# A change to a kernel

A Trainium2 kernel in raw Bass. Each change is traced through the code before it is run; then its result is given, and at the end why.

## The inputs

From the reference program:

~~~python
kernel_name = 'mk_gnn_preln_d1_gnn_r8_b2c915'
_drawn_inputs = setup_inputs
def setup_inputs(seed: int=0):
    np.random.seed(seed)
    _w = jnp.asarray
    def _rec_inputs():
        import jax
        import jax.numpy as jnp
        _gk = jax.random.key(seed)
        x = -0.000202 + 1 * jax.random.normal(jax.random.fold_in(_gk, 1), (6250, 128), jnp.float32)
        src = jax.random.randint(jax.random.fold_in(_gk, 2), (100000,), 0, 6250, jnp.int32)
        dst = jax.random.randint(jax.random.fold_in(_gk, 3), (100000,), 0, 6250, jnp.int32)
        _o = jnp.argsort(dst, stable=True)
        src = src[_o]
        dst = dst[_o]
        edge_attr_128 = 9.41057e-06 + 1 * jax.random.normal(jax.random.fold_in(_gk, 11), (100000, 128), jnp.float32)
        return (x, src, dst, edge_attr_128)
    x, src, dst, edge_attr_128 = _rec_inputs()
    def _L0_gnn_setup():
        import jax, jax.numpy as jnp
        import numpy as np
        ALPHA = 0.2
        N_NODES = 6250
        N_EDGES = 200000
        IN_F = 128
        OUT_F = 128
        key = jax.random.key(seed)
        k1, k2, k3, k4, k5 = jax.random.split(key, 5)
        x = jax.random.normal(k1, (N_NODES, IN_F), dtype=jnp.float32)
        edge = jax.random.randint(k2, (2, N_EDGES), 0, N_NODES, dtype=jnp.int64)
        edge_embed = jax.random.normal(k3, (N_EDGES, OUT_F), dtype=jnp.float32)
        a = jax.random.normal(k4, (OUT_F, IN_F + OUT_F), dtype=jnp.float32) * (1.414 * np.sqrt(2.0 / (OUT_F + IN_F + OUT_F)))
        a_2 = jax.random.normal(k5, (1, OUT_F), dtype=jnp.float32) * (1.414 * np.sqrt(2.0 / (1 + OUT_F)))
        return {'x': x, 'edge': edge, 'edge_embed': edge_embed, 'a': a, 'a_2': a_2}
    _L0_gnn_all = _L0_gnn_setup()
    _L0_gnn_in = {k: v for k, v in _L0_gnn_all.items() if k in ('a', 'a_2')}
    del _L0_gnn_all
    return {'x': x, 'src': src, 'dst': dst, 'edge_attr_128': edge_attr_128, 'L0_gnn_a': _L0_gnn_in['a'], 'L0_gnn_a_2': _L0_gnn_in['a_2']}
def setup_inputs(seed=0):
    import zlib
    import numpy as np
    out = dict(_drawn_inputs(seed))
    spreads = {}
    factors = {}
    for name, (base, spread) in spreads.items():
        noise = np.random.default_rng([zlib.crc32(name.encode()), seed]).standard_normal(out[name].shape)
        drawn = base * np.exp(spread * noise) if base else spread * noise
        out[name] = jnp.asarray(drawn.astype(out[name].dtype))
    for name, factor in factors.items():
        out[name] = (out[name] * factor).astype(out[name].dtype)
    return out
~~~

## The kernel

This version passes the check below. Parts that the changes do not touch are left out, as marked.

~~~python
from contextlib import ExitStack
import numpy as np
import concourse.bass as bass
from concourse import mybir
ALU = mybir.AluOpType
ACT = mybir.ActivationFunctionType
F32 = mybir.dt.float32
BF16 = mybir.dt.bfloat16
I16 = mybir.dt.int16
I32 = mybir.dt.int32
U32 = mybir.dt.uint32
AX_X = mybir.AxisListType.X
ENGINE = mybir.EngineType
P = 128
NODES, EDGES, FEAT = 6250, 100000, 128
EPS = 1e-5
SLOPE = 0.2
TINY = 1e-12
WINDOWS = -(-NODES // P)
BUCKETS = WINDOWS + 1
LAST_ROWS = NODES - (WINDOWS - 1) * P
COLS = EDGES // P
TAIL = EDGES - COLS * P
GT = 8
RG = 7
RT = GT * RG
ROUNDS = -(-(COLS + 1) // RT)
TILES = ROUNDS * RT
GROUPS = ROUNDS * RG
LAST_FULL = COLS - (GROUPS - 1) * GT
CHUNKS = [7, 14, 32, 28, 12, 5]
assert sum(CHUNKS) == GROUPS and RT >= BUCKETS - 1
FIRST_GROUP = [sum(CHUNKS[:c]) for c in range(len(CHUNKS))]
END_GROUP = [sum(CHUNKS[:c + 1]) for c in range(len(CHUNKS))]
NSTEPS = [n + RG for n in CHUNKS]
FIRST_STEP = [sum(NSTEPS[:c]) for c in range(len(CHUNKS))]
STEPS = sum(NSTEPS)
UNITS = STEPS // RG
MAXT = max(CHUNKS) * GT
FULL = len(CHUNKS) - 2
STEP_MASK = (1 << 18) - GT * P
assert STEPS * GT * P <= STEP_MASK and STEPS % RG == 0
SLOTS = 2 * RG
ROW = FEAT + 4
PROB, PLACE = FEAT, FEAT + 1
SPAN = 9
RING = 56
ROWS = 64
SHIFT = 14
EXACT = 1 << 23
NW = 3
FIN_UNITS = -(-WINDOWS // NW)
ADD_LAG = 2
BACKS = RG
PER_BANK = 3
X_PART = 12
LAST_TILES = COLS + 1 - (GROUPS - 1) * GT
NO_CHECK = "the table's entries are clamped on chip"
FETCH = 5
AHEAD = 3
LEAD = RG - 2
PLACE_BUFS = 4
BLOCKS = -(-TILES // P)
PLAN = [
    ("stats",), ("hots", 0), ("dots", 0, 12), ("count", 0), ("dots", 12, 17), ("base", 0), ("dots", 17, WINDOWS), ("nodes",),
    ("feed", 0, 1), ("feed", 1, 5, "hots", 1), ("base", 1), ("feed", 6, 1), ("feed", 7, 6, "self"), ("table", 0),
    ("feed", 13, 7, "hots", 2), ("base", 2), ("feed", 20, 1), ("pairs", 0, 0, 14, 21, 4), ("feed", 29, 4), ("table", 1),
    ("pairs", 1, 0, 21, 33, 4), ("feed", 45, 7, "hots", 3), ("base", 3), ("feed", 52, 1), ("table", 2), ("feed", 53, 12),
    ("pairs", 2, 0, 28, 65, 3), ("feed", 77, 3, "hots", 4), ("base", 4), ("feed", 80, 1), ("table", 3),
    ("pairs", 2, 28, 35, 81, 3), ("pairs", 2, 35, 39, 84, 2), ("feed", 86, 3), ("feed", 89, 3, "hots", 5), ("base", 5),
    ("feed", 92, 1), ("table", 4), ("pairs", 3, 0, 14, 93, 1), ("pairs", 3, 14, 21, 95, 2), ("table", 5),
    ("pairs", 3, 21, 28, 97, 1), ("pairs", 3, 28, 35, 98, 0),
    ("pairs", 4, 0, 19, 98, 0), ("pairs", 5, 0, 12, 98, 0),
]
def ring_slot(g):
    return (g + SHIFT) % RING
def chunk_of(g):
    return max(c for c in range(len(CHUNKS)) if FIRST_GROUP[c] <= g)
def reads_before(g):
    n = 1
    for what, *at in PLAN:
        if what == "feed" and at[2:3] == ["hots"]:
            n += sum(at[0] + j < g for j in range(at[1]))
    return n
def parts_to(c):
    return sum(next((at[1] for what, *at in PLAN if what == "feed" and at[2:] == ["hots", d]), 1) for d in range(c))
def run_feeds(engine, g0, n, feed_group):
    hi = g0 + n - 1
    assert not any(g0 < g <= hi for g in FIRST_GROUP)
    if g0 < RG:
        for g in range(g0, hi):
            feed_group(g, chunk_of(g0))
    elif n > 2:
        with engine.Fori(g0, hi) as g:
            feed_group(g, chunk_of(g0))
    elif n == 2:
        feed_group(g0, chunk_of(g0))
    feed_group(hi, chunk_of(hi + 1))
def share(total, part, parts):
    return range(total * part // parts, total * (part + 1) // parts)
def stretches(c, s0, s1, g0, per):
    whole = (s1 - s0) // RG
    cuts = {0, whole}
    for r in range(whole):
        a, b = s0 + RG * r, s0 + RG * (r + 1)
        ends = b + FETCH > NSTEPS[c] or (c == 0 and a == 0) or c >= FULL
        if ends or any(per and g0 + per * r < g <= g0 + per * (r + 1) for g in [*FIRST_GROUP, GROUPS]):
            cuts |= {r, r + 1}
    cuts = sorted(cuts)
    return list(zip(cuts, cuts[1:])), whole
def run_pairs(engine, c, s0, s1, g0, per, step):
    after = {(j + 1) * RG // per - 1: j for j in range(per)}
    runs, whole = stretches(c, s0, s1, g0, per)
    for lo, hi in runs:
        def body(r):
            for j in range(RG):
                at = FIRST_STEP[c] + s0 + j
                which = s0 + RG * r + j, at % RG, r + at // RG, j < RG - 1
                if j in after:
                    step(c, *which, g0 + per * r + after[j], chunk_of(g0 + per * lo + after[j] + 1))
                else:
                    step(c, *which, None, None)
        if hi - lo == 1:
            body(lo)
        else:
            with engine.Fori(lo, hi) as r:
                body(r)
    left = s1 - s0 - RG * whole
    if left:
        after = {(j + 1) * left // per - 1: j for j in range(per)} if whole == 0 else {}
        for j in range(left):
            at = FIRST_STEP[c] + s0 + RG * whole + j
            which = s0 + RG * whole + j, at % RG, at // RG, j < left - 1
            g = g0 + after[j] if j in after else None
            step(c, *which, g, None if g is None else chunk_of(g + 1))
def dve_hots(c):
    return 6 if c >= FULL else 4
def hot_buffer(k):
    return 2 if k == RG - 1 else k % 2
def gnn_kernel(nc, x, src, edge_attr, a, a_2, out):
    ctx = ExitStack()
    with ctx:
        def sb(name, shape, dt):
            return ctx.enter_context(nc.sbuf_tensor(name, shape, dt))
        def sem(name):
            return ctx.enter_context(nc.semaphore(name))
        ordered = nc.dram_tensor("ordered_rows", [STEPS * GT * P, ROW], F32, kind="Internal").ap()
        self_part = nc.dram_tensor("self_part", [P, WINDOWS * ROW], F32, kind="Internal").ap()
        places = nc.dram_tensor("places", [TILES, P], BF16, kind="Internal").ap()
        feed = sb("feed", [P, SLOTS * GT * ROW], F32)
        back = sb("back", [P, BACKS * GT * ROW], F32)
        acc = sb("acc", [P, (BUCKETS + SPAN - 1) * ROW], F32)
        table = sb("table", [65, STEPS * GT], I32)
        hots = sb("hots", [P, 3 * GT, P], F32)
        place_rows = sb("place_rows", [P, PLACE_BUFS, GT * P], BF16)
        place_hot = sb("place_hot", [P, GT * P], BF16)
        score_parts = sb("score_parts", [P, 3, BUCKETS], BF16)
        score_rest = sb("score_rest", [P, BUCKETS], F32)
        place16 = sb("place16", [P, TILES], I16)
        bucket = sb("bucket", [P, TILES], BF16)
        dest = sb("dest", [P, SLOTS * GT], I32)
        junk = sb("junk", [P, GT, P], BF16)
        chosen = sb("chosen", [P, GT, BUCKETS + 1], F32)
        empty = sb("empty", [P, 1, GT * ROW], F32)
        lanes = sb("lanes", [P, P], BF16)
        node_w = sb("node_w", [P, FEAT], F32)
        A2T = sb("A2T", [P, FEAT], F32)
        A1w = sb("A1w", [P, FEAT], F32)
        ident = sb("ident", [P, P], F32)
        ident_bf = sb("ident_bf", [P, P], BF16)
        below = sb("below", [P, P], BF16)
        ones_bf = sb("ones_bf", [P, P], BF16)
        zeros = sb("zeros", [1, PER_BANK * (FEAT + 1)], BF16)
        lane = sb("lane", [P, 1], F32)
        bucket_no = sb("bucket_no", [P, BUCKETS], F32)
        row_parts = sb("row_parts", [P, GT, BUCKETS], F32)
        bits = sb("bits", [P, 4, GT], I32)
        started = sb("started", [BUCKETS, MAXT + RT], BF16)
        slide = sb("slide", [P, 2 * ROWS], BF16)
        pick = sb("pick", [ROWS, ROWS], BF16)
        earlier = sb("earlier", [ROWS, ROWS], F32)
        every = sb("every", [ROWS, ROWS], F32)
        group_rows = sb("group_rows", [ROWS, BUCKETS], F32)
        more_rows = sb("more_rows", [ROWS, BUCKETS], F32)
        base = sb("base", [ROWS, BUCKETS], F32)
        base_parts = sb("base_parts", [ROWS, 2, 2, BUCKETS], BF16)
        first_tile = sb("first_tile", [BUCKETS, 1], F32)
# ... lines 188 to 202 left out
        psum_set = sb("psum_set", [65, MAXT + RT + GT], I16)
# ... lines 204 to 210 left out
        FIN_SLOTS = -(-2 * WINDOWS * FEAT // (GT * BUCKETS))
        LAST_OVER = max(g for g in range(GROUPS) if ring_slot(g) < FIN_SLOTS)
        a_sb = hots[:, 14:16, :].rearrange("p c f -> p (c f)")
        a2_row = hots[0:1, 16, :]
        ones_row = hots[0:1, 17, :]
        a2_wide = hots[:, 18, :]
        place_bf = hots[:, 0:RG, :].bitcast(BF16).rearrange("p c f -> p (c f)")[:, 0:TILES]
        placeT = hots[:, 20:24, :].bitcast(BF16).rearrange("p c f -> p (c f)")[:, 0:BLOCKS * P]
        stats = feed[:, (SLOTS * GT - 3) * ROW:(SLOTS * GT - 3) * ROW + 6 * WINDOWS]
        psum = ctx.enter_context(nc.psum_tensor("psum", [P, 8 * 512], F32))
        psum_sets = psum[:, 0:6 * 512].rearrange("p (s b f) -> p s b f", s=2, b=3)
        SCORES = 6
        SPARE, FIRST_TILE = 400, 504
        PIECE = 13 * GT
        CONSTS, EDGE_W, NUMBERS, LANES, ZERO = 7, 0, FEAT, 192, 192 + P
        assert FEAT + BUCKETS <= LANES
        assert SPARE >= GT * BUCKETS and SPARE + PIECE <= FIRST_TILE and SPARE + 2 * BUCKETS <= FIRST_TILE and MAXT // GT < ROWS
        def pair_pieces(c):
            npairs = NSTEPS[c] * GT
            return [(lo, min(npairs, lo + PIECE)) for lo in range(0, npairs, PIECE)]
        def pieces_to(c):
            return sum(len(pair_pieces(d)) for d in range(c))
        def bank(b, lo, n, rows=P):
            return psum[0:rows, b * 512 + lo:b * 512 + lo + n]
        names = """a_loaded src_loaded pool_set released landed fed vec hots_made totals_done totals_read rows_known sums_done tiles_done bases_done rank_ready rank_picked rank_summed row_bits dest_done
            place16_done first_done started_done pairs_done table_done place_made placeT_done placeT_copied place_stored
# ... lines 237 to 250 left out
        place_sem = [sem(f"place{k}") for k in range(RG)]
        filled = [sem(f"filled{c}") for c in range(len(CHUNKS))]
        scattered = [sem(f"scattered{k}") for k in range(RG)]
        back_sem = [sem(f"back{k}") for k in range(RG)]
        feed_g = feed[:, :].rearrange("p (g r) -> p g r", r=GT * ROW)
        back_g = back[:, :].rearrange("p (g r) -> p g r", r=GT * ROW)
        edge_cols = edge_attr[0:COLS * P, :].rearrange("(p t) f -> p t f", t=COLS)
# ... lines 258 to 260 left out
        fin_x = ring[:, 0:2 * WINDOWS * FEAT].bitcast(F32).rearrange("p (w f) -> p w f", f=FEAT)
        own_rows = feed[:, 0:WINDOWS * FEAT].rearrange("p (w f) -> p w f", f=FEAT)
        assert WINDOWS * FEAT <= RG * GT * ROW and ROUNDS % 2 == 0
        last_T = hots[:, 0:2 * NW, :].rearrange("p (s k) f -> p s k f", s=2)
        def x_windows(dst):
            whole = x[0:(WINDOWS - 1) * P, :].rearrange("(w p) f -> p w f", p=P)
            parts = [(dst[:, w:w + X_PART, 0:FEAT], whole[:, w:w + X_PART, :]) for w in range(0, WINDOWS - 1, X_PART)]
            return parts + [(dst[0:LAST_ROWS, WINDOWS - 1, 0:FEAT], x[(WINDOWS - 1) * P:NODES, :])]
        PRODUCT, ADD = 32, 64
        LAST_WIN, LAST_OUT = (BUCKETS - 1) * ROW, 5 * 512 + (PER_BANK - 1) * (FEAT + 1)
        def load_values(engine, S, what, n, most):
            _, vals = nc.values_load_multi_w_load_instructions(
                table[what:what + 1, bass.ds(S * GT, n)], engines=[engine],
                min_val=0, max_val=most, skip_runtime_bounds_check_because=NO_CHECK)
            return [nc.s_assert_within(v, 0, most, skip_runtime_bounds_check_because=NO_CHECK) for v in vals]
        LAST = len(CHUNKS) - 1
        FINAL_LOADS = (WINDOWS - 1) // X_PART + 1 + 1
        FULL_STEP = FIRST_STEP[FULL]
        def aparts(c, S):
            return (S - FIRST_STEP[c]) * (GT - dve_hots(c)) + sum(NSTEPS[d] * (GT - dve_hots(d)) for d in range(c))
        def scatters(k, c):
            return GT * -(-(END_GROUP[c] - k) // RG) - (GT - LAST_TILES if c == LAST and k == RG - 1 else 0)
        def row_tags(slot):
            return feed_g[:, bass.ds(slot, 1), :].rearrange("p g (u r) -> p (g u) r", r=ROW)
        FILL_AHEAD, HEAD_FILLS = 8, 2
        fill_chunk = [max(c for c in range(len(CHUNKS)) if FIRST_STEP[c] <= RG * u) for u in range(UNITS)]
        fill_at = {(0, 3): 2, (0, 5): 3, (0, 6): 4, (1, 1): 5, (1, 3): 6, (1, 5): 7, (2, 0): 8, (2, 2): 9, (2, 4): 10}
        assert fill_chunk[HEAD_FILLS] == 1 and list(fill_at.values()) == list(range(HEAD_FILLS, 3 + FILL_AHEAD))
# ... lines 289 to 292 left out
        def _(sp):
            def load(g, slot, k):
                sp.dma_start(row_tags(slot)[:, :, 0:FEAT], edge_cols[:, bass.ds(g * GT, GT), :])\
                  .then_inc(load_sem[k], 16)
            def load_places(g, k):
                rows = places[bass.ds(g * GT, GT), :].rearrange("(a t) p -> a (t p)", a=1)
                sp.dma_start(place_rows[:, bass.ds(g % PLACE_BUFS, 1), :].rearrange("p a n -> p (a n)"),
                             rows.to_broadcast([P, GT * P])).then_inc(place_sem[k], 16)
# ... lines 301 to 308 left out
            def fill(r, c):
                sp.dma_start(ordered_g[bass.ds(r * RG, RG), :, :].rearrange("g p r -> p g r"),
                             empty[:, :, :].to_broadcast([P, RG, GT * ROW])).then_inc(filled[c], 16)
# ... lines 312 to 316 left out
            def announce(r, k):
                sp.wait_ge(load_sem[k], 16 * (r + 1))
                sp.wait_ge(place_sem[k], 16 * (r + 1))
                sp.sem_inc(landed, 1)
            def next_places(r, k):
                sp.wait_ge(place_hot_done, r * RG + k + AHEAD - PLACE_BUFS + 1)
                load_places(r * RG + k + AHEAD, (k + AHEAD) % RG)
# ... lines 324 to 335 left out
            def pass_ahead(r, k):
                r, k = r + (k + LEAD) // RG, (k + LEAD) % RG
                announce(r, k)
                if not isinstance(r, int) or r * RG + k + AHEAD < GROUPS:
                    next_places(r, k)
            def later_round(r):
                for k in range(RG):
                    if not isinstance(r, int):
                        if k == 0:
                            fill(r + FILL_AHEAD, c)
                    elif (r, k) in fill_at:
                        fill(fill_at[r, k], fill_chunk[fill_at[r, k]])
                    elif k == 0 and 3 <= r < UNITS - FILL_AHEAD:
                        fill(r + FILL_AHEAD, fill_chunk[r + FILL_AHEAD])
                    sp.wait_ge(scattered[k], 16 * GT * r)
                    load((r + 1) * RG + k, ((r + 1) % 2) * RG + k, k)
                    pass_ahead(r, k)
            for r in range(1, 3):
                later_round(r)
            for c in [*range(1, len(CHUNKS)), None]:
                rounds = [r for r in range(3, ROUNDS - 2) if (fill_chunk + [None] * FILL_AHEAD)[r + FILL_AHEAD] == c]
                if len(rounds) < 3 or c is None:
                    for r in rounds:
                        later_round(r)
                else:
                    with sp.Fori(rounds[0], rounds[-1] + 1) as r:
                        later_round(r)
# ... lines 363 to 368 left out
            for k in range(RG):
                sp.wait_ge(scattered[k], 16 * GT * r)
                slot = ((r + 1) % 2) * RG + k
                if k < RG - 1:
                    load((r + 1) * RG + k, slot, k)
                else:
                    last = feed_g[:, slot, :].rearrange("p (u r) -> p u r", r=ROW)
                    sp.dma_start(last[:, 0:LAST_FULL, 0:FEAT],
# ... lines 377 to 383 left out
            def start_chunk(c):
                for k in range(RG):
                    sp.wait_ge(scattered[k], 16 * scatters(k, c))
                for S in range(FIRST_STEP[c], FIRST_STEP[c] + FETCH):
                    k = S % RG
                    sp.wait_ge(step_done, S - RG + 1)
                    sp.dma_start(back_g[:, k:k + 1, :], ordered_g[bass.ds(S, 1), :, :].rearrange("g p r -> p g r")).then_inc(back_sem[k], 16)
# ... lines 391 to 395 left out
            for i in range(WINDOWS // RG):
                sp.wait_ge(result_done, RG * (i + 1))
                n = RG if i < WINDOWS // RG - 1 else RG - 1
                sp.dma_start(out_w[:, RG * i:RG * i + n, :], fin_x[:, RG * i:RG * i + n, :]).then_inc(stored, 16)
            sp.dma_start(out[(WINDOWS - 1) * P:NODES, :], fin_x[0:LAST_ROWS, WINDOWS - 1, :]).then_inc(stored, 16)
            sp.wait_ge(stored, 16 * (WINDOWS // RG + 1))
        @block.gpsimd
        def _(pool):
# ... lines 404 to 406 left out
            pool.memset(empty[:, :, :], 0.0).then_inc(pool_set, 1)
            pool.iota(bucket_no[:, :], [[1, BUCKETS]], base=0, channel_multiplier=0,
                      allow_small_or_imprecise_dtypes=True).then_inc(pool_set, 1)
            pool.iota(lane[:, :], [[1, 1]], base=0, channel_multiplier=1,
                      allow_small_or_imprecise_dtypes=True).then_inc(pool_set, 1)
            pool.memset(below[:, :], 1.0).then_inc(pool_set, 1)
# ... lines 413 to 421 left out
            pool.wait_ge(pool_set, 16)
            pool.affine_select(out=below[:, :], in_=below[:, :], compare_op=ALU.is_gt, fill=0.0, base=0,
                               pattern=[[1, P]], channel_multiplier=-1).then_inc(pool_set, 1)
            pool.affine_select(out=slide[:, :], in_=slide[:, :], compare_op=ALU.not_equal, fill=1.0, base=-ROWS,
                               pattern=[[1, 2 * ROWS]], channel_multiplier=0).then_inc(pool_set, 1)
            for m in (ident, ident_bf):
                pool.affine_select(out=m[:, :], in_=m[:, :], compare_op=ALU.not_equal, fill=1.0, base=0,
                                   pattern=[[-1, P]], channel_multiplier=1).then_inc(pool_set, 1)
            pool.iota(pair_no[:, :], [[1, MAXT + RT]], base=0, channel_multiplier=0,
                      allow_small_or_imprecise_dtypes=True).then_inc(pool_set, 1)
            pool.iota(psum_set[:, 0:(MAXT + RT) // (2 * GT) * 2 * GT], [[0, (MAXT + RT) // (2 * GT)], [3 * 512, 2], [0, GT]],
                      base=0, channel_multiplier=0, allow_small_or_imprecise_dtypes=True).then_inc(pool_set, 1)
            pool.iota(psum_set[:, (MAXT + RT) // (2 * GT) * 2 * GT:], [[3 * 512, (GT + (MAXT + RT) % (2 * GT)) // GT], [0, GT]],
                      base=0, channel_multiplier=0, allow_small_or_imprecise_dtypes=True).then_inc(pool_set, 1)
            tags = feed[:, :].rearrange("p (n r) -> p n r", r=ROW)
            pool.memset(tags[:, :, FEAT:ROW], 0.0).then_inc(pool_set, 1)
            pool.iota(lanes[:, :], [[1, P]], base=0, channel_multiplier=0,
                      allow_small_or_imprecise_dtypes=True).then_inc(pool_set, 1)
            pool.memset(pick[:, :], 0.0).then_inc(extra_set, 1)
            pool.memset(earlier[:, :], 1.0).then_inc(extra_set, 1)
            pool.memset(every[:, :], 1.0).then_inc(extra_set, 1)
            pool.wait_ge(extra_set, 3)
            pool.affine_select(out=pick[:, :], in_=pick[:, :], compare_op=ALU.not_equal, fill=1.0, base=0,
                               pattern=[[-1, ROWS]], channel_multiplier=1).then_inc(extra_set, 1)
            pool.affine_select(out=earlier[:, :], in_=earlier[:, :], compare_op=ALU.is_gt, fill=0.0, base=0,
                               pattern=[[1, ROWS]], channel_multiplier=-1).then_inc(extra_set, 1)
            pool.wait_ge(extra_set, 5)
            pool.affine_select(out=pick[:, :], in_=pick[:, :], compare_op=ALU.not_equal, fill=1.0, base=1 - ROWS,
                               pattern=[[0, ROWS]], channel_multiplier=1).then_inc(extra_set, 1)
            def scatter_round(r, parity):
                for k in range(RG):
# ... lines 453 to 461 left out
                    pool.sem_inc(released, 1)
                    for u in range(LAST_TILES if isinstance(r, int) and r == ROUNDS - 1 and k == RG - 1 else GT):
                        n = slot * GT + u
                        if first and u < GT - 1:
# ... lines 466 to 468 left out
                        pool.indirect_dma_start(
                            out=ordered, out_offset=bass.IndirectOffsetOnAxis(ap=dest[:, n:n + 1], axis=0),
                            in_=feed[:, n * ROW:(n + 1) * ROW], in_offset=None,
                        ).then_inc(scattered[k], 16)
            r = 0
            while r < ROUNDS:
# ... lines 475 to 477 left out
                if r % 2 == 0 and run >= 4:
# ... lines 479 to 481 left out
                    r += run // 2 * 2
                else:
                    scatter_round(r, r % 2)
                    r += 1
# ... lines 486 to 491 left out
        def _(act):
# ... lines 493 to 516 left out
            def fill(r):
                act.dma_start(ordered_g[r * RG:(r + 1) * RG, :, :].rearrange("g p r -> p g r"),
                              empty[:, :, :].to_broadcast([P, RG, GT * ROW])).then_inc(filled[fill_chunk[r]], 16)
            for r in range(HEAD_FILLS):
                fill(r)
            def node_relu():
                act.wait_ge(var_done, 1)
                act.activation(rstd[:, :], moments[:, :, 1], ACT.Sqrt, bias=eps_col[:, :]).then_inc(std_done, 1)
                for w in range(WINDOWS):
                    act.activation(acc[:, w * ROW:w * ROW + FEAT], acc[:, w * ROW:w * ROW + FEAT], ACT.Relu,
                                   bias=moments[:, w, 0:1]).then_inc(relu_done, 1)
            def windows_of(n):
                return slice(NW * n, min(WINDOWS, NW * n + NW))
            def save(n):
                at = windows_of(n)
                act.wait_ge(self_done, n + 1)
                act.copy(acc_w[:, at, 0:FEAT], bank(2 + n % 2, 0, (at.stop - at.start) * P).rearrange("p (k f) -> p k f", f=P))\
                   .then_inc(self_copied, 1)
# ... lines 535 to 563 left out
            def feed_group(g, c):
                if not isinstance(g, int) or g > 0:
                    scale_rows(g - 1)
                if isinstance(g, int) and g == GROUPS - 1:
                    scale_rows(g)
                if isinstance(g, int) and (0, g) in fill_at:
                    fill(fill_at[0, g])
            def read_back(S, k):
                act.dma_start(back_g[:, k:k + 1, :],
                              ordered_g[bass.ds(S, 1), :, :].rearrange("g p r -> p g r")).then_inc(back_sem[k], 16)
            def start_chunk(c):
                if 0 < c < LAST - 1:
                    act.wait_ge(step_done, FIRST_STEP[c] - RG + FETCH)
                for q in range(RG):
                    act.wait_ge(scattered[q], 16 * scatters(q, c))
                if c < LAST - 1:
                    for S in range(FIRST_STEP[c], FIRST_STEP[c] + FETCH):
                        read_back(S, S % RG)
            def step(c, s, k, turn):
                S = FIRST_STEP[c] + s
                if not isinstance(S, int) or S >= 2:
                    act.wait_ge(step_done, S - 1)
                if not isinstance(s, int) or s + FETCH < NSTEPS[c]:
                    read_back(S + FETCH, (k + FETCH) % RG)
                act.wait_ge(back_sem[k], 16 * (turn + 1))
                if isinstance(S, int) and S == 0:
                    act.wait_ge(self_saved, 16)
                if not isinstance(S, int) or S > 0:
                    act.wait_ge(act_hot, S)
                tags = back_g[:, k, :].rearrange("p (u r) -> p u r", r=ROW)
                n, mine = dve_hots(c), GT - dve_hots(c)
                for u in range(n, GT):
                    v = u - n
                    act.activation(apart[:, v * P:(v + 1) * P], lanes[:, :], ACT.Abs, bias=tags[:, u, PLACE:PLACE + 1],
                                   scale=-1.0).then_inc(apart_done, 1)
                act.wait_ge(apart_done, aparts(c, S) + mine)
                u0 = hot_buffer(k) * GT
                act.activation(hots[:, u0 + n:u0 + GT, :].rearrange("p u n -> p (u n)"), apart[:, 0:mine * P], ACT.Relu,
                               bias=1.0, scale=-1.0).then_inc(act_hot, 1)
                if c >= FULL and FULL_STEP + ADD_LAG <= S:
                    act.wait_ge(acc_done, S - ADD_LAG + 1)
                    act.copy(psum_sets[:, S % 2, 1:, 0:PER_BANK * (FEAT + 1)],
                             empty[:, 0, 0:2 * PER_BANK * (FEAT + 1)].rearrange("p (b f) -> p b f", b=2)).then_inc(rest_cleared, 1)
            def paired(c, s, k, turn, more, g, of):
                step(c, s, k, turn)
                if g is not None:
                    feed_group(g, of)
            for what, *at in PLAN:
                if what == "stats":
                    node_relu()
                elif what == "feed" and len(at) > 2:
                    for j in range(at[1]):
                        feed_group(at[0] + j, None)
                        for n in share(FIN_UNITS, j, at[1]) if at[2] == "self" else ():
                            self_unit(n)
                elif what == "feed":
                    run_feeds(act, *at[:2], feed_group)
                elif what == "pairs":
                    if at[1] == 0:
                        start_chunk(at[0])
# ... lines 624 to 636 left out
        def _(pe):
# ... lines 638 to 652 left out
            def hots_of(g, u, n):
                return hots_ring[:, bass.ds(ring_slot(g), 1), u * BUCKETS:(u + n) * BUCKETS]
            def totals(c, part, parts, g=None):
                if g is not None:
                    pe.wait_ge(rank_picked, g + 1)
                todo = share(CHUNKS[c], part, parts)
                for n in todo:
                    pe.wait_ge(hots_made, FIRST_GROUP[c] + n + 1)
                    last = pe.matmul(bank(SCORES, 0, GT * BUCKETS, ROWS), slide[:, ROWS - n:2 * ROWS - n],
                                     hots_of(FIRST_GROUP[c] + n, 0, GT).rearrange("p a n -> p (a n)"),
                                     start=n == todo[0], stop=n == todo[-1])
                last.then_inc(totals_done, 1)
            def base_sums(c):
                pe.wait_ge(rows_known, parts_to(c + 1))
                if c == 0:
                    pe.wait_ge(extra_set, 6)
                n = CHUNKS[c]
                pe.matmul(bank(SCORES, SPARE, BUCKETS, n), earlier[0:n, 0:n], group_rows[0:n, :], start=True, stop=True)
                pe.matmul(bank(SCORES, SPARE + BUCKETS, BUCKETS, n), every[0:n, 0:n], group_rows[0:n, :], start=True, stop=True)                  .then_inc(sums_done, 1)
# ... lines 672 to 686 left out
            def table_sums(c):
                pe.wait_ge(bases_done, c + 1)
                pe.matmul(bank(SCORES, FIRST_TILE, 1, BUCKETS), tiles_before[0:1, c % 2, :], ident[0:1, 0:1], start=True, stop=True)\
                  .then_inc(first_done, 1)
                pe.wait_ge(started_done, c + 1)
                for n, (lo, hi) in enumerate(pair_pieces(c)):
                    if n > 0:
                        pe.wait_ge(piece_read, pieces_to(c) + n)
                    pe.matmul(bank(SCORES, SPARE, hi - lo, 65), ones_bf[0:BUCKETS, 0:65], started[:, lo:hi],
                              start=True, stop=True).then_inc(pairs_done, 1)
            def self_product(n):
                pe.wait_ge(selfT_copied, n + 1)
                if n >= 2:
                    pe.wait_ge(self_copied, n - 1)
                for k in range(min(WINDOWS, NW * n + NW) - NW * n):
                    last = pe.matmul(bank(2 + n % 2, k * P, P), last_T[:, n % 2, k, :], A1w[:, :], start=True, stop=True)
                last.then_inc(self_done, 1)
            def self_unit(n):
                if n == 0:
                    pe.wait_ge(relu_done, WINDOWS)
                if n >= 2:
                    pe.wait_ge(selfT_copied, n - 1)
                for k, w in enumerate(range(NW * n, min(WINDOWS, NW * n + NW))):
                    last = pe.transpose(bank(n % 2, k * P, P), acc_w[:, w, 0:FEAT], ident[:, :])
                last.then_inc(selfT_done, 1)
                if n > 0:
                    self_product(n - 1)
                if n == FIN_UNITS - 1:
                    self_product(n)
            def look_up(g):
                pe.wait_ge(place_hot_done, g + 1)
                pe.wait_ge(rank_picked, g + 1)
                if isinstance(g, int):
                    pe.wait_ge(totals_read, reads_before(g))
                for u in range(GT):
                    for part in range(3):
                        last = pe.matmul(bank(SCORES, u * BUCKETS, BUCKETS), place_hot[:, u * P:(u + 1) * P],
                                         score_parts[:, part, :], start=part == 0, stop=part == 2)
                last.then_inc(node_scores, 1)
            def feed_group(g, c, sort=None):
                if not isinstance(g, int) or g < GROUPS - 1:
                    block_ranks(g + 1, c)
                    if sort is not None:
                        totals(*sort, g + 1)
                    look_up(g + 1)
            ahead = []
            def step(c, s, k, turn, more, g, of):
                S = FIRST_STEP[c] + s
                if g is not None and (not isinstance(g, int) or g < GROUPS - 1):
                    block_ranks(g + 1, of)
                outs = ahead.pop() if ahead else load_values(ENGINE.PE, S, PRODUCT, GT, LAST_OUT)
                if not isinstance(S, int) or S >= 2:
                    pe.wait_ge(acc_done, S - 1)
                if isinstance(S, int) and S == 0:
                    pe.wait_ge(rest_zero, 1)
                pe.matmul(psum_sets[:, bass.ds(S % 2, 1), 0, 0:PER_BANK * (FEAT + 1)], zeros[:, 0:P], zeros[:, :],
                          start=True, stop=False, skip_group_check=True)
                for u in range(GT):
                    if u == 0:
                        pe.wait_ge(dve_hot, S + 1)
                        if c >= FULL and S >= FULL_STEP + ADD_LAG:
                            pe.wait_ge(rest_cleared, S - ADD_LAG - FULL_STEP + 1)
                    if u == dve_hots(c):
                        pe.wait_ge(act_hot, S + 1)
                    if u == GT // 2:
                        if more:
                            ahead.append(load_values(ENGINE.PE, S + 1, PRODUCT, GT, LAST_OUT))
                    n = (k * GT + u) * ROW
                    last = pe.matmul(psum[:, bass.ds(outs[u], FEAT + 1)], hots[:, hot_buffer(k) * GT + u, :],
                                     back[:, n:n + FEAT + 1], start=False, stop=u == GT - 1,
                                     skip_group_check=True)
                last.then_inc(step_done, 1)
                if g is not None and (not isinstance(g, int) or g < GROUPS - 1):
                    look_up(g + 1)
            for what, *at in PLAN:
                if what == "hots":
                    totals(at[0], 0, 1)
                elif what == "base":
                    base_sums(at[0])
                elif what == "table":
                    table_sums(at[0])
                elif what == "nodes":
                    block_ranks(0, 0)
                    pe.wait_ge(parts_done, 1)
                    look_up(0)
                elif what == "feed" and at[2:3] == ["hots"]:
                    for j in range(at[1]):
                        feed_group(at[0] + j, chunk_of(at[0] + j + 1), (at[3], j, at[1]))
                elif what == "feed" and at[2:3] == ["self"]:
                    for j in range(at[1]):
                        feed_group(at[0] + j, chunk_of(at[0] + j + 1))
                        for n in share(FIN_UNITS, j, at[1]):
                            self_unit(n)
                elif what == "feed":
                    run_feeds(pe, *at, feed_group)
                elif what == "pairs":
                    if at[1] == 0:
                        pe.wait_ge(table_done, at[0] + 1)
                    run_pairs(pe, *at, step)
            pe.wait_ge(acc_done, STEPS)
            def last_products(n):
                pe.wait_ge(scaledT_copied, n + 1)
                if n >= 2:
                    pe.wait_ge(result_done, NW * (n - 1))
                for k in range(min(WINDOWS, NW * n + NW) - NW * n):
                    last = pe.matmul(bank(2 + n % 2, k * P, P), last_T[:, n % 2, k, :], A2T[:, :], start=True, stop=True)
                last.then_inc(out_ready, 1)
# ... lines 794 to 803 left out
        def _(dve):
            made = [0]
            def done(ins):
                made[0] += 1
                ins.then_inc(vec, 1)
                dve.wait_ge(vec, made[0])
# ... lines 810 to 815 left out
            def make_hots(g, n):
                shape = [P, n * GT, BUCKETS]
                dve.tensor_tensor(hots_ring[:, ring_slot(g):ring_slot(g) + n, :].rearrange("p g (t w) -> p (g t) w", w=BUCKETS),
                                  bank(CONSTS, NUMBERS, BUCKETS).rearrange("p (a w) -> p a w", a=1).to_broadcast(shape),
                                  bucket[:, g * GT:(g + n) * GT].rearrange("p (t a) -> p t a", a=1).to_broadcast(shape),
                                  ALU.is_equal).then_inc(hots_made, n)
            def add_totals(c, part):
                n = parts_to(c) + part + 1
                dve.wait_ge(totals_done, n)
                rows = group_rows if part == 0 else more_rows
                dve.tensor_reduce(rows[:, :], bank(SCORES, 0, GT * BUCKETS, ROWS).rearrange("p (u b) -> p b u", u=GT),
                                  axis=AX_X, op=ALU.add).then_inc(totals_read, 1)
                dve.wait_ge(totals_read, n)
                if part == 0:
                    dve.sem_inc(rows_known, 1)
                else:
                    dve.tensor_tensor(group_rows[:, :], group_rows[:, :], more_rows[:, :], ALU.add).then_inc(rows_known, 1)
            def base_chunk(c):
                n = CHUNKS[c]
                dve.wait_ge(sums_done, c + 1)
                ti, tiles, to, before = (v[0:n, :] for v in (window_tiles_i, window_tiles, tiles_to, tiles_before[:, c % 2, :]))
# ... lines 837 to 841 left out
                dve.wait_ge(tiles_done, c + 1)
                done(dve.scalar_tensor_tensor(out=base[0:n, :], in0=before, scalar=float(P), in1=bank(SCORES, SPARE, BUCKETS, n),
                                              op0=ALU.mult, op1=ALU.add))
                whole, rest = base_parts[0:n, c % 2, 0, :], base_parts[0:n, c % 2, 1, :]
                dve.tensor_copy(whole, base[0:n, :]).then_inc(vec, 1)
                dve.memset(base_parts[:, c % 2, 1, :], float(FIRST_STEP[c] * GT * P)).then_inc(vec, 1)
                made[0] += 2
                dve.wait_ge(vec, made[0])
                dve.tensor_tensor(rest, base[0:n, :], whole, ALU.subtract).then_inc(bases_done, 1)
            def table_chunk(c):
                if c == 0:
# ... lines 853 to 866 left out
                passed = since.rearrange("q (s n) -> q s n", n=GT)
                adds = table[ADD:ADD + 1, s0 * GT:s0 * GT + npairs].rearrange("q (s n) -> q s n", n=GT)
                row, wide = float(ROW), FEAT + 1
                done(dve.tensor_tensor(passed, steps, steps[:, :, 0:1].to_broadcast([65, npairs // GT, GT]), ALU.subtract))
# ... lines 871 to 880 left out
                done(dve.scalar_tensor_tensor(out=wrap, in0=since, scalar=float(wide), in1=wrap, op0=ALU.mult, op1=ALU.add))
                dve.tensor_copy(table[PRODUCT:PRODUCT + 1, s0 * GT:s0 * GT + npairs], wrap[PRODUCT:PRODUCT + 1])\
                   .then_inc(table_done, 1)
                dve.wait_ge(table_done, c + 1)
# ... lines 885 to 903 left out
            def node_dots(lo, hi):
                dve.wait_ge(weights_copied, 4)
                for w in range(lo, hi):
                    dve.wait_ge(relu_done, w + 1)
                    dve.scalar_tensor_tensor(out=node_terms[:, w, :], in0=acc[:, w * ROW:w * ROW + FEAT], scalar=1.0,
                                             in1=node_w[:, :], op0=ALU.mult, op1=ALU.mult,
                                             accum_out=score[:, w:w + 1]).then_inc(dots_done, 1)
            def nodes():
                dve.wait_ge(std_done, 1)
                done(dve.reciprocal(rstd[:, :], rstd[:, :]))
                dve.wait_ge(dots_done, WINDOWS)
                full, rest = score[:, :], score_rest[:, 0:WINDOWS]
                done(dve.tensor_tensor(full, full, rstd[:, :], ALU.mult))
                done(dve.tensor_copy(score_parts[:, 0, 0:WINDOWS], full))
                done(dve.tensor_tensor(rest, full, score_parts[:, 0, 0:WINDOWS], ALU.subtract))
                done(dve.tensor_copy(score_parts[:, 1, 0:WINDOWS], rest))
                done(dve.tensor_tensor(rest, rest, score_parts[:, 1, 0:WINDOWS], ALU.subtract))
                dve.tensor_copy(score_parts[:, 2, 0:WINDOWS], rest).then_inc(parts_done, 1)
# ... lines 922 to 940 left out
            def start_places(g):
                dve.wait_ge(landed, g + 1)
                dve.tensor_scalar(place_hot[:, :], place_rows[:, bass.ds(g % PLACE_BUFS, 1), :].rearrange("p a n -> p (a n)"),
                                  lane[:, :], None, ALU.is_equal).then_inc(place_hot_done, 1)
            def pick_ranks(g):
                dve.wait_ge(rank_ready, g + 1)
                dve.tensor_tensor(row_parts[:, :, :], bank(SCORES, 0, GT * BUCKETS).rearrange("p (t w) -> p t w", w=BUCKETS),
                                  hots_ring[:, bass.ds(ring_slot(g), 1), :].rearrange("p a (t w) -> p (a t) w", w=BUCKETS),
                                  ALU.mult).then_inc(rank_picked, 1)
            def edge_dot(g, u):
                dve.scalar_tensor_tensor(out=junk[:, u, :],
                                         in0=feed[:, bass.ds(((g % SLOTS) * GT + u) * ROW, FEAT)],
                                         scalar=1.0, in1=bank(CONSTS, EDGE_W, FEAT), op0=ALU.mult, op1=ALU.mult,
                                         accum_out=chosen[:, u, BUCKETS:BUCKETS + 1]).then_inc(edge_dots, 1)
            def start_group(g, todo=(), c=None, part=None):
                start_places(g)
                for u in range(GT):
                    if u == GT // 2:
                        for h in todo:
                            make_hots(h, 1)
                        pick_ranks(g)
                    edge_dot(g, u)
                    rank_rows(g, u)
                    if todo and u == GT - 2:
                        add_totals(c, part)
# ... lines 966 to 983 left out
            def feed_group(g, c):
                end_group(g)
                if not isinstance(g, int) or g < GROUPS - 1:
                    start_group(g + 1)
            def feed_and_make(g0, n, c):
                for j in range(n):
                    todo = [FIRST_GROUP[c] + i for i in share(CHUNKS[c], j, n)]
                    end_group(g0 + j)
                    start_group(g0 + j + 1, todo, c, j)
            def add_step(S, first_win, others):
# ... lines 994 to 997 left out
                def wait():
                    dve.wait_ge(step_done, S + 1)
                    if not isinstance(S, int) or S > 0:
                        dve.wait_ge(acc_done, S)
                if others is None:
                    wait()
                    dve.tensor_tensor(sums, sums, new, ALU.add).then_inc(acc_done, 1)
                    return
                with dve.If(others >= PER_BANK * ROW):
                    wait()
# ... lines 1008 to 1013 left out
            def add_back(S):
                if isinstance(S, int) and S >= FULL_STEP:
                    add_step(S, load_values(ENGINE.DVE, S, ADD, 1, LAST_WIN)[0], None)
                else:
                    add_step(S, *load_values(ENGINE.DVE, S, ADD, 2, LAST_WIN))
            def step(c, s, k, turn, more, g, of):
                S = FIRST_STEP[c] + s
                lag = not isinstance(S, int) or S >= ADD_LAG
                if isinstance(S, int) and S == 0:
                    dve.wait_ge(self_saved, 16)
                    dve.memset(psum_sets[:, :, 1:, 0:PER_BANK * (FEAT + 1)], 0.0).then_inc(rest_zero, 1)
                    dve.memset(acc[:, :], 0.0).then_inc(acc_zero, 1)
                    dve.wait_ge(acc_zero, 1)
                if lag:
                    add_back(S - ADD_LAG)
                if g is not None:
                    end_group(g)
                dve.wait_ge(back_sem[k], 16 * (turn + 1))
                n = dve_hots(c)
                shape, u0 = [P, n, P], hot_buffer(k) * GT
                tags = back_g[:, k, :].rearrange("p (u r) -> p u r", r=ROW)
                dve.tensor_tensor(hots[:, u0:u0 + n, :],
                                  bank(CONSTS, LANES, P).rearrange("p (a n) -> p a n", a=1).to_broadcast(shape),
                                  tags[:, 0:n, PLACE:PLACE + 1].to_broadcast(shape),
                                  ALU.is_equal).then_inc(dve_hot, 1)
                if g is not None and (not isinstance(g, int) or g < GROUPS - 1):
                    start_group(g + 1)
            for what, *at in PLAN:
                if what == "hots":
                    dve.wait_ge(consts_done, 3)
                    make_hots(FIRST_GROUP[at[0]], CHUNKS[at[0]])
                elif what == "count":
                    add_totals(at[0], 0)
                elif what == "dots":
                    node_dots(*at)
                elif what == "base":
                    base_chunk(at[0])
                elif what == "table":
                    table_chunk(at[0])
                elif what == "stats":
                    node_stats()
                elif what == "nodes":
# ... lines 1056 to 1058 left out
                    for u in range(GT):
                        edge_dot(0, u)
                        rank_rows(0, u)
                elif what == "feed" and at[2:3] == ["hots"]:
                    feed_and_make(at[0], at[1], at[3])
                elif what == "feed":
                    run_feeds(dve, *at[:2], feed_group)
                elif what == "pairs":
# ... lines 1067 to 1079 left out
            def add_self(n):
                for w in range(NW * n, min(WINDOWS, NW * n + NW)):
                    dve.scalar_tensor_tensor(out=fin_x[:, w, :], in0=own_rows[:, w, :], scalar=kept[:, w:w + 1],
                                             in1=fin_x[:, w, :], op0=ALU.mult, op1=ALU.add).then_inc(self_added, 1)
            def result(n):
                dve.wait_ge(out_ready, n + 1)
                for k, w in enumerate(range(NW * n, min(WINDOWS, NW * n + NW))):
                    if n % 2:
                        dve.wait_ge(pool_added, n // 2 + 1)
                    else:
                        dve.wait_ge(self_added, w - NW * (n // 2) + 1)
                    dve.scalar_tensor_tensor(out=fin_x[:, w, :], in0=bank(2 + n % 2, k * P, P), scalar=inv[:, w:w + 1],
                                             in1=fin_x[:, w, :], op0=ALU.mult, op1=ALU.add).then_inc(result_done, 1)
# ... lines 1093 to 1098 left out
_INS = [("x", F32), ("src", I32), ("edge_attr_128", F32), ("L0_gnn_a", F32), ("L0_gnn_a_2", F32)]
def kernel(x, src, dst, edge_attr_128, L0_gnn_a, L0_gnn_a_2):
# ... lines 1101 to 1105 left out
    for name, dt in _INS:
        arr = np.ascontiguousarray(given[name])
        arrays[f"in_{name}"] = arr
        args.append(nc.dram_tensor(f"in_{name}", arr.shape, dt, kind="ExternalInput").ap())
    args.append(nc.dram_tensor("out_0", (NODES, FEAT), F32, kind="ExternalOutput").ap())
# ... lines 1111 to 1114 left out
~~~

## The check

Each version is built for the chip and then run in the instruction-level simulator with its race detector on. The run must end, and the outputs must be finite and agree with the reference within bounds. A version can fail by a data race, a semaphore race, a deadlock, NaN or inf, wrong values, a read of memory that it has not written, or a refusal by the build. The simulator fills memory that was never written with NaN and refuses most reads of bytes that still belong to an earlier tile.

## Change 1, to the kernel above

~~~diff
--- before.py
+++ after.py
@@ -28,7 +28,7 @@
 TILES = ROUNDS * RT
 GROUPS = ROUNDS * RG
 LAST_FULL = COLS - (GROUPS - 1) * GT
-CHUNKS = [7, 14, 32, 28, 12, 5]
+CHUNKS = [7, 14, 34, 26, 12, 5]
 assert sum(CHUNKS) == GROUPS and RT >= BUCKETS - 1
 FIRST_GROUP = [sum(CHUNKS[:c]) for c in range(len(CHUNKS))]
 END_GROUP = [sum(CHUNKS[:c + 1]) for c in range(len(CHUNKS))]
@@ -65,11 +65,10 @@
     ("stats",), ("hots", 0), ("dots", 0, 12), ("count", 0), ("dots", 12, 17), ("base", 0), ("dots", 17, WINDOWS), ("nodes",),
     ("feed", 0, 1), ("feed", 1, 5, "hots", 1), ("base", 1), ("feed", 6, 1), ("feed", 7, 6, "self"), ("table", 0),
     ("feed", 13, 7, "hots", 2), ("base", 2), ("feed", 20, 1), ("pairs", 0, 0, 14, 21, 4), ("feed", 29, 4), ("table", 1),
-    ("pairs", 1, 0, 21, 33, 4), ("feed", 45, 7, "hots", 3), ("base", 3), ("feed", 52, 1), ("table", 2), ("feed", 53, 12),
-    ("pairs", 2, 0, 28, 65, 3), ("feed", 77, 3, "hots", 4), ("base", 4), ("feed", 80, 1), ("table", 3),
-    ("pairs", 2, 28, 35, 81, 3), ("pairs", 2, 35, 39, 84, 2), ("feed", 86, 3), ("feed", 89, 3, "hots", 5), ("base", 5),
-    ("feed", 92, 1), ("table", 4), ("pairs", 3, 0, 14, 93, 1), ("pairs", 3, 14, 21, 95, 2), ("table", 5),
-    ("pairs", 3, 21, 28, 97, 1), ("pairs", 3, 28, 35, 98, 0),
+    ("pairs", 1, 0, 21, 33, 4), ("feed", 45, 2), ("feed", 47, 7, "hots", 3), ("base", 3), ("feed", 54, 1), ("table", 2), ("feed", 55, 11),
+    ("pairs", 2, 0, 28, 66, 3), ("feed", 78, 2, "hots", 4), ("base", 4), ("feed", 80, 1), ("table", 3),
+    ("pairs", 2, 28, 35, 81, 3), ("pairs", 2, 35, 41, 84, 2), ("feed", 86, 2), ("table", 4), ("feed", 88, 3, "hots", 5), ("base", 5),
+    ("feed", 91, 1), ("table", 5), ("pairs", 3, 0, 14, 92, 1), ("pairs", 3, 14, 28, 94, 2), ("pairs", 3, 28, 33, 98, 0),
     ("pairs", 4, 0, 19, 98, 0), ("pairs", 5, 0, 12, 98, 0),
 ]
 def ring_slot(g):
@@ -134,7 +133,7 @@
             g = g0 + after[j] if j in after else None
             step(c, *which, g, None if g is None else chunk_of(g + 1))
 def dve_hots(c):
-    return 6 if c >= FULL else 4
+    return 6 if c >= FULL - 1 else 4
 def hot_buffer(k):
     return 2 if k == RG - 1 else k % 2
 def gnn_kernel(nc, x, src, edge_attr, a, a_2, out):
~~~

### Trace

1. The diff by hunk.
 - `CHUNKS`: chunks 2 and 3 go from 32, 28 groups to 34, 26. This moves `FIRST_GROUP`, `FIRST_STEP`, `NSTEPS`, `MAXT`, `psum_set`, `started`, `pair_no` and the pieces in PSUM bank 6.
 - `PLAN`: new feed, pair, base and table order; hots 4 in two parts; table 4 before base 5; table 5 before pairs 3.
 - `dve_hots`: 6 from chunk 3 on. It touches `hots`, `apart`, `apart_done`, `act_hot` and `dve_hot`.

2. Constants. 7+14+34+26+12+5 = 98 = `GROUPS`. `FIRST_GROUP` = 0, 7, 21, 55, 81, 93. `NSTEPS` = 14, 21, 41, 33, 19, 12, so `STEPS` = 140 and 140 % 7 = 0. `FIRST_STEP` = 0, 14, 35, 76, 109, 128. `MAXT` = 272, and `MAXT // GT` = 34 < 64. The asserts hold.

3. Are the widths that follow `MAXT` consistent? `started` has 328 columns = 41*8. `psum_set` has 336. Its first iota covers 328//16 = 20 pairs, 320 columns; the second has (8 + 328 % 16)//8 = 2 blocks of 8, so 336 are written. Chunk 2 starts at odd step 35, and even with one block of offset needs 8 + 328 = 336. Growth is a few tens of bytes per named buffer; several allocations are left out, so no total can be formed.

4. Pieces. `PIECE` = 104, so chunk 2 goes from 3 pieces to 4, the last of 16 columns; chunk 3 keeps 3. `pair_pieces` and `pieces_to` set the `piece_read` waits generically. 400 + 104 = 504 = `FIRST_TILE`, so there is no overlap. The DVE side lies in `table_chunk`, partly left out.

5. Does a base sum over 34 rows fit? `earlier[0:34, 0:34]` and `group_rows[0:34]` lie within 64 rows. The output covers 34 partitions in one bank, with `start=True, stop=True`; the next group uses other columns, and the clear by `start` touches bits, not data. Row 63 carries the memset of `FIRST_STEP[c] * GT * P`: 76*1024 = 19*4096 is exact in bf16. Bases reach at most 328*128 = 41984 < 65536, so the rest after rounding is at most 128, an exact bf16 integer.

6. Fills. `fill_chunk[u]` tests `FIRST_STEP[c] <= 7u`. Unit 10 (step 70) remains chunk 2 and unit 11 (77) becomes chunk 3, as with 74 before. Step 76 lies in unit 10, filled under chunk 2, whose scatters come earlier. Unit 15 is issued by SP in round 7, and chunk 3 first scatters at group 55, round 7, k=6. The waits in `scatter_round` are partly left out; the unit counts they follow do not move.

7. Feed coverage: 45–46, 47–53, 54, 55–65; pairs 2 gives 4*3 feeds, 66–77; then 78–79, 80; 81–83; 84–85; 86–87, 88–90, 91; 92–93; 94–97. Each group appears once. `run_feeds` sees no chunk start in (55, 65], (45, 46] or (86, 87].

8. Pair loops.
 - Chunk 2, 0..28: no cut, one Fori of 4, and `b + FETCH` = 33 ≤ 41; the chunk argument is 3 for groups 67..78.
 - 28..35: a single body. 35..41: `whole` = 0, six left, `after` = {2:0, 5:1}, feeds 84, 85.
 - Chunk 3, 0..14: the boundary 93 in (92, 93] cuts r=0, so `chunk_of(93)` = 5 is passed; r=1 is also single.
 - 14..28: r=1 meets `GROUPS` = 98 in (96, 98], so group 97 is an integer and ACT scales both 96 and 97.
 - 28..33: five steps, `per` 0, empty `after`.
 Read-backs stop at s = 27 in chunk 3 (27+5 = 32 < 33). Slots: S=76 gives k=6, turn 10; S=77 gives k=0, turn 11.

9. Does chunk 3's early read-back overwrite a live slot? `act.wait_ge(step_done, FIRST_STEP[c] - RG + FETCH)` is 74. S=80 uses slot 3, last used by S=73, which 74 covers. `scatters(q, 3)` needs groups to 80; ACT has scaled up to 90 after feed 91. Chunk 2 needs groups to 54, scaled by feed 55 and followed by feeds to 65. No cycle appears.

10. Parts of hots. `parts_to` = 0, 1, 6, 13, 20, 22, 25. Feed 47: `reads_before(48)` = 14 and DVE's n = 13+0+1 = 14. Feeds 78, 79 give 21, 22, and `base_sums(4)` waits 22. `share(12, j, 2)` gives six groups a part. Ring reuse: groups 55..80 displace at most group 24 while feeds 47..53 run; 81..92 displace 25..36; 93..97 displace 37..41. All those are finished. `LAST_OVER` stays 73. Chunk 2's two extra groups use slots 11 and 12; the ring's other views are partly left out.

11. Moved table 4. Its inputs come from base 4, and `tiles_before[:, c % 2]` parity 0 is intact, since base 5 writes parity 1. PE reaches `table_sums(4)` after `look_up(88)`, which waits `rank_picked` 89, so DVE's `pick_ranks(88)` read of bank 6 is over. Base 5's sums wait for `rows_known` 25, incremented by DVE after `dve.wait_ge(table_done, c + 1)`. Table increments stay in the order 0 to 5.

12. Base 5 is now followed by feed 91, whose PE part is `block_ranks(92, 4)`, not a group of chunk 5. Can PE write bank 6 while DVE still reads base 5's sums? A wait on base 4 alone would not stop it. However, the bank still holds the scores from `look_up(91)`, which DVE consumes in `end_group(91)`, after `base_chunk(5)` in DVE order. Replacing those scores must await that consumption, as for every group, and `base_chunk` closes its sums read by `done(...)` with a wait on `vec`. `block_ranks` and `end_group` are partly left out, so the exact wait is unseen; the printed order supports safety. `look_up(92)` additionally waits `rank_picked` 93, issued after `base_chunk(5)`. Chunk 5's first rank, 93, comes in feed 92, after base 5.

13. `dve_hots`. In chunk 3 DVE makes tiles 0–5 and ACT 6–7; PE waits `act_hot` at u=6. At S=76 buffer 2 (k=6), and later buffers 0 and 1, DVE writes tiles 4 and 5 that ACT wrote earlier. The last PE read was step 69 for buffer 2, or S-2 for the others; `add_back(S - ADD_LAG)` waits `step_done` ≥ S-1. PE had awaited ACT's write before reading, which completes the order. `aparts` for S=76 is (14+21+41)*4 = 304, then 2 per step: this matches the increments. `rest_cleared` stays tied to `FULL`, and its count from step 111 is unchanged.

14. Weighing. No count, slot or buffer disagrees. The riskiest new access is PE's bank-6 write after base 5, closed by the DVE program order around `dve.wait_ge(vec, made[0])` as far as printed; the small SBUF growth is the other residue. The forecast is that the version passes.

Verdict before the run: it passes the check (chance of passing: 83 in 100).

### Result

The version passed the check. It also gave the right result on a Trainium2 chip.

## Why change 1 passed

A near version failed with a data race:

~~~text
PsumBankConflict: PSUM bank conflict (core 0): DVE READ(psum) and the earlier PE WRITE(psum) both use PSUM bank 6, partitions 0-31, and nothing orders them: the earlier instruction is PE instruction #4048 and engine DVE is only synchronized with PE instructions through #4047.
Prior Instruction I-13972 :  PE Matmult wait:S[bases_done]>=5 out=[dt.float32@psum_set+3576:[[4096, 50], [1, 1]]] in=[dt.float32@ident_set:[[128, 1], [1, 1]], dt.float32@tiles_before_set:[[100, 1], [1, 50]]] start_tensor_calc=True stop_tensor_calc=True tile_size=(32, 64) tile_position=(0, 0)  update:S[first_done]++1
[cut]
~~~

From that version to this one:

~~~diff
--- before.py
+++ after.py
@@ -68,6 +68,6 @@
     ("pairs", 1, 0, 21, 33, 4), ("feed", 45, 2), ("feed", 47, 7, "hots", 3), ("base", 3), ("feed", 54, 1), ("table", 2), ("feed", 55, 11),
     ("pairs", 2, 0, 28, 66, 3), ("feed", 78, 2, "hots", 4), ("base", 4), ("feed", 80, 1), ("table", 3),
-    ("pairs", 2, 28, 35, 81, 3), ("pairs", 2, 35, 41, 84, 2), ("feed", 86, 2), ("feed", 88, 3, "hots", 5), ("base", 5),
-    ("table", 4), ("feed", 91, 1), ("table", 5), ("pairs", 3, 0, 14, 92, 1), ("pairs", 3, 14, 28, 94, 2), ("pairs", 3, 28, 33, 98, 0),
+    ("pairs", 2, 28, 35, 81, 3), ("pairs", 2, 35, 41, 84, 2), ("feed", 86, 2), ("table", 4), ("feed", 88, 3, "hots", 5), ("base", 5),
+    ("feed", 91, 1), ("table", 5), ("pairs", 3, 0, 14, 92, 1), ("pairs", 3, 14, 28, 94, 2), ("pairs", 3, 28, 33, 98, 0),
     ("pairs", 4, 0, 19, 98, 0), ("pairs", 5, 0, 12, 98, 0),
 ]
~~~

The place most easily broken is PSUM bank 6, which holds both the base sums at `SPARE` and the first-tile column at `FIRST_TILE`. Before the first matmul of `table_sums(4)` PE waits only for `bases_done` ≥ 5, which base 4 already gives; that says nothing about base 5.

The near version put `("table", 4)` directly after `("base", 5)`. PE could then issue the first-tile matmul right behind base 5's sums. The message shows that matmul: it waits `S[bases_done]>=5` and writes at 3576 = 6*512 + 504, as PE #4048, while DVE is ordered only through #4047. The DVE read is cut from the message. The matmul issued just before, which carries `sums_done` for base 5, fits #4047, so the read is one of base 5's sums in `base_chunk(5)`: the printed `in1=bank(SCORES, SPARE, BUCKETS, n)` or one in that function's left-out lines.

In the passing order table 4 precedes hots 5. PE's `base_sums(5)` waits `rows_known` ≥ 25, which DVE raises only after `dve.wait_ge(table_done, c + 1)`. Table 5 comes after feed 91, whose `look_up(92)` waits `rank_picked` ≥ 93, and it also waits for base 5's own `bases_done`. In the original plan `("feed", 92, 1)` stood between, with `look_up(93)` waiting for `rank_picked` ≥ 94.

The deciding rule, that two engines may not be in one bank and quadrant unordered, is in the message and in the Trainium skill's PSUM page.

The trace in hindsight. The forecast was right. Step 11 decided it: it checked bank 6 before the moved table 4, and placed base 5's sums after `table_done`.

Step 13 is false in "or S-2 for the others": where DVE first takes over tiles 4 and 5, S=77 and S=78, the last PE reads were steps 74 and 75, so S-3. The wait `step_done` ≥ S-1 covers this too.

Step 12 rests on left-out lines of `block_ranks` and `end_group`; steps 4, 6 and 10 also name unseen lines, and step 3 formed no space total. The pass settles those doubts for this version in the simulator, and the run on a chip gave the right result. Step 14 ranks step 12's write as riskiest, while the near run failed on the table-after-base order.

To carry over. When plan entries that share a PSUM bank are reordered across engines, check for each PE write which wait proves that DVE's last read of that bank is over; a wait on an older chunk's counter, already met, proves nothing about the newer chunk's read.
